# A change to a kernel

A Trainium2 kernel in raw Bass. Each change is traced through the code before it is run; then its result is given, and at the end why.

## The inputs

From the reference program:

~~~python
kernel_name = 'mk_conv_attn_hybrid_d2_conv_nhwc256_r2_813df9'
~~~

The reference program's inputs, by name, type and shape:

~~~text
x: float32 [2, 32, 32, 128]
L0_conv_qkv_w: float32 [128, 384]
L0_conv_qkv_b: float32 [384]
L0_conv_rpb: float32 [8, 13, 13]
L0_conv_proj_w: float32 [128, 128]
L0_conv_proj_b: float32 [128]
L0_conv_g1_w: float32 [128, 32]
L0_conv_g1_b: float32 [32]
L0_conv_g2_w: float32 [32, 1]
L0_conv_g2_b: float32 [1]
L0_conv_ln_g: float32 [128]
L0_conv_ln_b: float32 [128]
L1_attn_Wt: float32 [128, 32]
L1_attn_Wx: float32 [128, 32]
L1_attn_bh: float32 [32]
L1_attn_Wa: float32 [32, 1]
L1_attn_ba: float32 [1]
L1_ffn_gate_w: float32 [128, 8]
L1_ffn_gate_b: float32 [8]
L1_ffn_w1: float32 [8, 128, 512]
L1_ffn_b1: float32 [8, 512]
L1_ffn_w2: float32 [8, 512, 128]
L1_ffn_b2: float32 [8, 128]
~~~

## The kernel

This version passes the check below. Parts that the changes do not touch are left out, as marked.

~~~python
from contextlib import ExitStack
import numpy as np
import concourse.bass as bass
from concourse import mybir
F32 = mybir.dt.float32
I32 = mybir.dt.int32
U32 = mybir.dt.uint32
ALU = mybir.AluOpType
ACT = mybir.ActivationFunctionType
AX = mybir.AxisListType.X
P = 128
B, HT, WD, C = 2, 32, 32, 128
NT = B * HT * WD
L = HT * WD
ROWS = P // WD
NB = NT // P
BPI = NB // B
KW_ = 7
HALO = KW_ // 2
NH, HD = 8, 16
HP = 32
NG = 4
TOP, INNER, BOTTOM = range(3)
KEY_ROWS = (ROWS + 4, ROWS + 2 * HALO, ROWS + 4)
KEYS = tuple(rows * WD for rows in KEY_ROWS)
# ... lines 26 to 28 left out
VB = 12
NR = 2 * NB
RPI = NR // B
RS = 16
BS = RS // 2
U = 32
DEPTH = 4
GH = C // 4
QPG = P // U
CH = 8
NE, FF = 8, 512
FC = FF // P
# ... lines 41 to 45 left out
HL = L // 2
BPH = BPI // 2
T = NB * CH
BIG = 1e30
FLT_MAX = float(np.finfo(np.float32).max)
SCALE = float(HD) ** -0.5
# ... lines 52 to 68 left out
def value_tokens(n):
    img, k = divmod(n, VB)
    return img * L + ((0, P, L - 2 * P, L - P)[k] if k < 4 else WD + (k - 4) * P)
def chunks_before(rho):
    return sum(CHUNKS[kind_of(p // 2)] for p in range(rho))
# ... lines 74 to 81 left out
class Chain:
# ... lines 83 to 88 left out
    def end(self):
        self.eng.sem_clear(self.sem)
        self.n = 0
# ... lines 92 to 96 left out
def rsqrt_turn(nc, link, y, half, w):
    link(nc.vector.tensor_tensor(w, y, half, ALU.mult))
    link(nc.vector.tensor_tensor(w, w, y, ALU.mult))
    link(nc.vector.scalar_tensor_tensor(y, w, 1.5, y, ALU.subtract, ALU.mult))
def rsqrt_one(nc, link, y, half, w):
    link(nc.vector.tensor_scalar(w.bitcast(I32), half.bitcast(I32), 1, None, ALU.arith_shift_right))
    link(nc.vector.tensor_scalar(y.bitcast(I32), w.bitcast(I32), -1.0, float(0x5F3759DF - (1 << 22) - (1 << 31)), ALU.mult, ALU.add))
    for _ in range(3):
# ... lines 105 to 111 stand in the diff
class Group:
    def __init__(self, block, half, first, units):
        self.block, self.half, self.first, self.units = block, half, first, units
# ... lines 115 to 120 stand in the diff
def tiles_of_unit(u):
    g = GROUPS[GROUP_AT[u]]
    k = u - g.first
    base = g.block * U
    if g.half is None:
        return [(c * L, 0, L, base + c * CH + k, k, c) for c in range(QPG)]
# ... lines 127 to 134 stand in the diff
    return BEGIN[rho]
def turn_step(rho, c):
    return begin(rho) + 4 + c
def values_step(rho):
    return begin(rho) + 4 + CHUNKS[kind_of(rho // 2)]
def sums_step(j):
# ... lines 141 to 143 left out
def project_step(j):
    t = values_step(2 * j + 1) + 3
    while t - 9 in PEND:
        t += 1
    return t
def round_at(t, step):
    return next((rho for rho in range(RS, NR) if step(rho) == t), None)
# ... lines 151 to 153 left out
    return next(((rho, c) for rho in range(RS, NR) for c in range(CHUNKS[kind_of(rho // 2)])
                 if turn_step(rho, c) == t), None)
# ... lines 156 to 172 left out
def program(nc, cst_d, xT_d, x_d, top_d, inner_d, bottom_d, w1_d, w2_d, b2_d, xbuf_d, out_d):
    with ExitStack() as ctx:
        def sb(name, shape, dt=F32):
            return ctx.enter_context(nc.sbuf_tensor(name, shape, dt))
        def sem(name):
            return ctx.enter_context(nc.semaphore(name))
        cst = sb("cst", [P, CST_COLS])
        def c_(name, lo=0, hi=None):
            a, b = CST[name]
            return cst[:, a + lo:(a + hi if hi is not None else b)]
        xT = sb("xT", [P, NT])
        x_one = sb("x_one", [P, NB, C + 1])
        x_all = x_one[:, :, 0:C]
        y_all = sb("y_all", [P, NB, C])
        gate = sb("gate", [P, NB])
# ... lines 188 to 190 left out
        kT = conv[:, 2 * L:3 * L]
        vals = conv[:, 3 * L:3 * L + VB * NH * HP].rearrange("p (n h d) -> p n h d", n=VB, h=NH)
        ring = [front[:, i * QPG * L:(i + 1) * QPG * L] for i in range(DEPTH)]
# ... lines 194 to 233 left out
        k4 = sb("k4", [P, NT])
        q4 = sb("q4", [P, B * L // QPG])
# ... lines 236 to 247 left out
        lnh = sb("lnh", [P, NB])
        lny = sb("lny", [P, NB])
        lnw = sb("lnw", [P, NB])
# ... lines 251 to 267 left out
        ps = ctx.enter_context(nc.psum_tensor("ps", [P, 8 * 512], F32))
        def bank(i, lo=0, hi=512):
            return ps[:, 512 * i + lo:512 * i + hi]
# ... lines 271 to 274 left out
        q_done, k_done, v_done, g1_done = sem("q_done"), sem("k_done"), sem("v_done"), sem("g1_done")
        q_ready, k_ready, v_ready, g1_ready = sem("q_ready"), sem("k_ready"), sem("v_ready"), sem("g1_ready")
        gz_done, gt_ready = sem("gz_done"), sem("gt_ready")
        s_done, n_ready, p_ready, pt_done = sem("s_done"), sem("n_ready"), sem("p_ready"), sem("pt_done")
        ptd_ready, pta_ready, pv_done = sem("ptd_ready"), sem("pta_ready"), sem("pv_done")
        ots_ready, z_done, rz_ready, zt_done = sem("ots_ready"), sem("z_done"), sem("rz_ready"), sem("zt_done")
        otn_ready, proj_done, y_ready = sem("otn_ready"), sem("proj_done"), sem("y_ready")
# ... lines 282 to 285 left out
        ln_scale, ln_rows, ln_last = sem("ln_scale"), sem("ln_rows"), sem("ln_last")
        t_ready = [sem(f"t_ready{i}") for i in range(4)]
        tT_done, tT_ready = sem("tT_done"), sem("tT_ready")
        k4_done, k4_ready, q4_done, q4_ready = sem("k4_done"), sem("k4_ready"), sem("q4_done"), sem("q4_ready")
        pool_sums, dve_sums, h_ready, h_used = sem("pool_sums"), sem("dve_sums"), sem("h_ready"), sem("h_used")
# ... lines 291 to 295 left out
        ld_xe, ld_xr = [sem(f"ld_xe{i}") for i in range(4)], [sem(f"ld_xr{i}") for i in range(2)]
        xeT_done, xeT_ready = sem("xeT_done"), sem("xeT_ready")
        w1_done, h_out = sem("w1_done"), sem("h_out")
        w2_done, ye_ready, y_out = sem("w2_done"), sem("ye_ready"), sem("y_out")
        ge_ready, prb_ready, b2w_ready, dest_ready = sem("ge_ready"), sem("prb_ready"), sem("b2w_ready"), sem("dest_ready")
        out_st = sem("out_st")
# ... lines 302 to 308 stand in the diff
        def act_turned(rho, c):
            return chunks_before(rho) - rho + (1 if c == 0 else 2)
        def turn_bank(rho, c):
            return 4 + (chunks_before(rho) + c) % 2
        def probs_before(rho, c):
            t = turn_step(rho, c)
            return turn_uses(t) + (t in ROWS_STEPS)
        def main_before(p, half):
            t = PEND[p] + 3 + half
# ... lines 318 to 324 stand in the diff
                return (0, HL) if n < 6 else (0, 0)
            if g.block < BPI:
                return (0, L) if n < 2 else (0, HL)
            return (0, L) if n < 2 else (0, HL) if n == 2 else (0, 0)
        def slot_bank(k):
# ... lines 330 to 333 left out
        block = ctx.enter_context(nc.Block())
        @block.sync
        def _(sp):
# ... lines 337 to 344 left out
            sp.dma_start(x_all[:, :, :], x_d.rearrange("(n p) c -> p n c", p=P)).then_inc(ld_x, 16)
# ... lines 346 to 348 left out
            for past, table in ((2, bottom_d), (RPI, top_d), (RPI + 2, bottom_d)):
                sp.wait_ge(n_ready, NG * past)
# ... lines 351 to 362 left out
            sp.wait_ge(h_used, T)
            for i in range(2):
                sp.wait_ge(scattered[i], 16 * NB // 2)
            def fetch(to, lo, hi, c0, c1, done):
                src = xbuf_d[lo * P:hi * P, c0:c1].rearrange("(n p) c -> p n c", p=P)
                sp.dma_start(to[:, lo:hi, :], src).then_inc(done, 16)
# ... lines 369 to 375 left out
            for i in range(2):
                sp.wait_ge(t2_st[i], 16 * NB // 2)
        @block.gpsimd
        def _(pool):
# ... lines 380 to 390 left out
            def scale_rows(n, lo, hi):
                pool.wait_ge(ln_scale, n)
                for j in range(lo, hi):
                    last = nc.gpsimd.tensor_scalar(y_all[:, j, :], y_all[:, j, :], mvs[:, j, 0:1], lny[:, j:j + 1],
                                                   ALU.subtract, ALU.mult)
                chain(last)
                chain.end()
            def weigh_rows(name, op, lo, hi, done=False):
                rows = y_all[:, lo:hi, :]
                last = nc.gpsimd.tensor_tensor(rows, rows, c_(name)[:, None, :].broadcast_to([P, hi - lo, C]), op)
                if done:
                    last.then_inc(ln_rows, 1)
                else:
                    chain(last)
                    chain.end()
            def normal_rows(n, lo, hi):
                pool.wait_ge(ln_last, n)
                for j in range(lo, hi):
                    last = nc.gpsimd.tensor_scalar(x_all[:, j, :], y_all[:, j, :], mvs[:, j, 0:1], lny[:, j:j + 1],
                                                   ALU.subtract, ALU.mult)
                last.then_inc(t_ready[lo // 4], 1)
            pool.wait_ge(ld_rest, 16)
            scale_rows(1, 0, 4)
# ... lines 414 to 430 stand in the diff
                        last = nc.gpsimd.tensor_scalar(ring[u % DEPTH][:, at + lo:at + hi],
                                                       k4[:, img * L + k0 + lo:img * L + k0 + hi], q4[:, m:m + 1],
                                                       1.0, ALU.add, ALU.mult)
                last.then_inc(pool_sums, 1)
            def normed(p):
                r = rec[p % 2]
                pool.wait_ge(sy_ready, p + 1)
                nc.gpsimd.tensor_scalar(r[:, 0:C], r[:, C:2 * C], mv[:, 0:1], sy[:, :], ALU.subtract,
                                        ALU.mult).then_inc(xn_ready, 1)
            def scatter(i):
                pool.wait_ge(slot_ready, i + 1)
                if i == 0:
                    pool.wait_ge(blank_st, 16)
# ... lines 444 to 457 stand in the diff
                if rows_8 + 2 <= t < rows_8 + 6:
                    scale_rows(3, t - rows_8 + 6, t - rows_8 + 7)
                if t == rows_8 + 6:
                    weigh_rows("lng", ALU.mult, 8, 12)
                if t == rows_8 + 7:
                    weigh_rows("lnb", ALU.add, 8, 12, done=True)
                if rows_8 + 10 <= t < rows_8 + 14:
# ... lines 465 to 491 left out
            for i in range(2):
                pool.wait_ge(t2_st[i], 16 * NB // 2)
# ... lines 494 to 500 left out
        def _(pe):
            pe.wait_ge(ld_cst, 16)
            def query_key_rows(w, i, to, done):
                nc.tensor.matmul(bank(to), c_(w), xT[:, i * 512:(i + 1) * 512], start=True, stop=True).then_inc(done, 1)
# ... lines 505 to 509 left out
            def value_rows(group, to):
                for n in range(4):
                    at = value_tokens(4 * group + n)
# ... lines 513 to 528 left out
            def score(rho, g, to):
                j, r = divmod(rho, 2)
                img, at = divmod(j, BPI)
                k0, n = first_key(j), KEYS[kind_of(j)]
# ... lines 533 to 535 left out
            def scores(rho):
                if rho:
                    pe.wait_ge(n_ready, NG * rho)
# ... lines 539 to 541 left out
            def score_pair(rho, pair):
                pe.wait_ge(n_ready, NG * rho + 2 * pair)
# ... lines 544 to 546 left out
            def turn_probs(rho, c):
                j, r = divmod(rho, 2)
                if c == 0:
                    pe.wait_ge(p_ready, NG * (rho + 1))
                if c >= 2:
                    pe.wait_ge(pta_ready, act_turned(rho, 0))
                elif rho:
                    past = CHUNKS[kind_of((rho - 1) // 2)] - 2 + c
                    if past == 1:
                        pe.wait_ge(ptd_ready, rho)
                    else:
                        pe.wait_ge(pta_ready, act_turned(rho - 1, past))
                for g in range(NG):
                    last = nc.tensor.transpose(bank(turn_bank(rho, c), g * P, (g + 1) * P),
                                               prob[rho % 3][:, g, c * P:(c + 1) * P], c_("ident"))
                last.then_inc(pt_done, 1)
# ... lines 563 to 580 left out
            def values(rho):
                pe.wait_ge(ptd_ready, rho + 1)
                pe.wait_ge(pta_ready, act_turned(rho, 0 if CHUNKS[kind_of(rho // 2)] == 2 else 2))
# ... lines 584 to 586 left out
            def values_late(t, rho):
                chunks = CHUNKS[kind_of(rho // 2)]
                if rho == RS:
                    pe.wait_ge(ots_ready, BS)
# ... lines 591 to 600 left out
            def sums(j):
                pe.wait_ge(ots_ready, j + 1)
                if j:
                    pe.wait_ge(y_ready, j)
                else:
                    pe.wait_ge(ld_rest, 16)
                    pe.wait_ge(gt_ready, 1)
                head_sums(j).then_inc(z_done, 1)
# ... lines 609 to 613 left out
            def sums_late(t, j):
                pe.wait_ge(sixth_read, sixth_reads(values_step(2 * j + 1)) + 1)
                if j == BS:
                    pe.wait_ge(y_ready, BS)
# ... lines 618 to 624 left out
            def spread(j):
                pe.wait_ge(rz_ready, j + 1)
                spread_sums(j).then_inc(zt_done, 1)
# ... lines 628 to 636 left out
            def project(j):
                pe.wait_ge(otn_ready, j + 1)
                project_heads(j).then_inc(proj_done, 1)
# ... lines 640 to 642 left out
            def turn_tokens(half, to):
                pe.wait_ge(t_ready[half], (1, 2, 4, 4)[half])
                for k in range(4):
                    last = nc.tensor.transpose(bank(to, k * P, (k + 1) * P), x_all[:, 4 * half + k, :], c_("ident"))
                last.then_inc(tT_done, 1)
            def key_half(half, to):
                pe.wait_ge(tT_ready, half + 1)
                nc.tensor.matmul(bank(to), c_("wx4"), xT[:, half * 512:(half + 1) * 512],
                                 start=True, stop=True).then_inc(k4_done, 1)
            def query_columns(half, to):
                pe.wait_ge(tT_ready, half + 1)
                by4 = xT[:, half * HL:(half + 1) * HL].rearrange("p (m g) -> p g m", g=QPG)
                for g in range(QPG):
                    last = nc.tensor.matmul(bank(to, 0, P)[g * U:(g + 1) * U, :], c_("wt"), by4[:, g, :],
                                            start=True, stop=True)
                last.then_inc(q4_done, 1)
# ... lines 659 to 662 left out
            pe.wait_ge(k_ready, 1)
# ... lines 664 to 670 left out
            pe.wait_ge(k_ready, 2)
            pe.wait_ge(v_ready, 3)
            pe.wait_ge(pads_ready, 1)
            for rho in range(RS):
                if rho + 1 < RS:
                    scores(rho + 1)
                if rho >= 3 and rho % 2:
                    project((rho - 3) // 2)
                if rho:
                    values(rho - 1)
# ... lines 681 to 702 stand in the diff
                if half == 0:
                    pe.wait_ge(h_ready, t + 1)
                    if t == 0:
                        pe.wait_ge(q4_ready, 1)
                    if t == g.first and leasts_before(n) > 0:
                        pe.wait_ge(least_ready, leasts_before(n))
                tiles = tiles_of_unit(t)
                for at, _, keys, _, row, c in (tiles if keys_whole(t) else tiles[half * QPG:(half + 1) * QPG]):
                    to, at = (half, at + half * HL) if keys_whole(t) else (n % 2, at)
# ... lines 712 to 714 left out
                if half:
                    last.then_inc(h_used, 1)
# ... lines 717 to 736 left out
            def logits(t, p):
                misc_free(t)
                nc.tensor.matmul(bank(7, NH, NH + NE), xnT[:, :], c_("gate"), start=True, stop=True).then_inc(misc_done, 1)
            def counts(t, p):
                pe.wait_ge(oh_ready, p + 1)
                misc_free(t)
                at = bank(7, NH + NE, NH + 2 * NE)
                nc.tensor.matmul(at, c_("tri"), oh[:, :], start=True, stop=False)
                nc.tensor.matmul(at, ones[:, :], osum[:, :], start=False, stop=True).then_inc(misc_done, 1)
# ... lines 746 to 752 stand in the diff
                        pe.wait_ge(k_ready, 3)
                        pe.wait_ge(q4_ready, 2)
                    if rho == RPI + 3:
                        pe.wait_ge(q_ready, 8)
                    if rho == RPI + 4:
                        pe.wait_ge(k_ready, 4)
                    score_pair(rho, 0)
# ... lines 760 to 771 stand in the diff
                if t == ENTRY:
                    pe.wait_ge(n_ready, NG * (RPI + 3))
                    query_key_rows("wqe", 3, 2, q_done)
                    query_key_rows("wqo", 3, 3, q_done)
                if t == ENTRY + 3:
                    pe.wait_ge(n_ready, NG * (RPI + 4))
                    query_key_rows("wk", 3, 2, k_done)
                if t in ROWS_STEPS:
                    if turn_uses(t):
                        pe.wait_ge(turn_copied, turn_uses(t))
                    value_rows(3 + ROWS_STEPS.index(t), 4).then_inc(turn_done, 1)
                j = block_at(t, sums_step)
                if j is not None:
                    sums_late(t, j)
                j = block_at(t, spread_step)
                if j is not None:
                    spread_late(t, j)
                j = block_at(t, project_step)
                if j is not None:
# ... lines 791 to 799 stand in the diff
                    turn_tokens(2, 3)
                if t == KEYS_2:
                    key_half(2, 2)
                    query_columns(2, 3)
                if t == rows_15 + 2:
                    pe.wait_ge(q4_ready, 3)
# ... lines 806 to 808 left out
                if t == rows_15 + 4:
                    pe.wait_ge(q4_ready, 4)
# ... lines 811 to 865 left out
            pe.wait_ge(misc_read, misc_uses(END))
# ... lines 867 to 875 left out
        def _(act):
            act.wait_ge(small_ready, 1)
            def query_rows(img, i, r, frm):
                act.wait_ge(q_done, 4 * img + 2 * i + r + 1)
                nc.scalar.activation(q_par[r][:, i * 512:(i + 1) * 512], bank(frm), ACT.Identity,
                                     bias=sbq[:, r:r + 1], scale=SCALE).then_inc(q_ready, 1)
            def soften(rho, gs):
                j, r = divmod(rho, 2)
                n = KEYS[kind_of(j)]
                for g in gs:
                    act.wait_ge(n_ready, NG * rho + g + 1)
                    p = prob[rho % 3][:, g, 0:n]
                    nc.scalar.activation(p, p, ACT.Exp, bias=mn[rho % 3][:, g:g + 1],
                                         scale=-1.0).then_inc(p_ready, 1)
            def turned(rho, c):
                act.wait_ge(pt_done, chunks_before(rho) + c + 1)
                if c == 0 and rho >= 2:
                    act.wait_ge(pv_done, rho - 1)
                nc.scalar.activation(pts[rho % 2][:, c, :], bank(turn_bank(rho, c)), ACT.Copy).then_inc(pta_ready, 1)
            def heads_out(j):
                act.wait_ge(pv_done, 2 * j + 2)
                if j >= 2:
                    act.wait_ge(otn_ready, j - 1)
                nc.scalar.activation(ots[j % 2][:, :], bank(6, 0, 2 * P), ACT.Copy).then_inc(ots_ready, 1)
            def tokens_out(half, frm):
                act.wait_ge(tT_done, half + 1)
                nc.scalar.activation(xT[:, half * 512:(half + 1) * 512], bank(frm), ACT.Copy).then_inc(tT_ready, 1)
            def keys_out(half, frm):
                act.wait_ge(k4_done, half + 1)
                nc.scalar.activation(k4[:, half * 512:(half + 1) * 512], bank(frm), ACT.Copy).then_inc(k4_ready, 1)
# ... lines 906 to 911 left out
            nc.scalar.activation(g1, bank(7), ACT.Relu, bias=c_("bg1")).then_inc(g1_ready, 1)
            for rho in range(RS):
                if rho >= 2 and rho % 2 == 0:
                    heads_out((rho - 2) // 2)
                if rho == 0:
                    act.wait_ge(gz_done, 1)
                    nc.scalar.activation(gt[:, :].rearrange("p (g k) -> p k g", g=NG),
                                         bank(7, 0, NB).rearrange("p (k g) -> p k g", g=NG), ACT.Tanh,
                                         bias=hg2b[:, :], scale=0.5).then_inc(gt_ready, 1)
# ... lines 921 to 943 stand in the diff
                lo = 0
                if GROUPS[FINAL[p]].half is not None:
# ... lines 946 to 954 stand in the diff
                rho = round_at(t - 2, begin)
                if rho is not None:
                    soften(rho, (0, 1))
                rho = round_at(t - 3, begin)
                if rho is not None:
                    soften(rho, (2, 3))
            def turned_slots(q):
                for i in range(2):
                    act.wait_ge(xeT_done, 2 * q + i + 1)
                    n, at = (3 - i) * P, (5 * q + 3 * i) * P
                    nc.scalar.activation(xeT[:, at:at + n], bank(4 + i, 0, n), ACT.Copy).then_inc(xeT_ready, 1)
            def rectified(e):
                if e >= 2:
                    act.wait_ge(w2_done, (e - 2) // 2 * 5 + (2 if e % 2 == 0 else 5))
                for c in range(FC):
                    act.wait_ge(w1_done, FC * e + c + 1)
                    nc.scalar.activation(h[e % 2][:, c, :], bank(c, 0, CAP), ACT.Relu,
                                         bias=c_("b1", e * FC + c, e * FC + c + 1)).then_inc(h_out, 1)
# ... lines 973 to 987 left out
        def _(dve):
            link = Chain(dve, dve_chain)
            dve.wait_ge(ld_cst, 16)
            nc.vector.tensor_scalar(sbq[:, :], cst[:, CST["bqe"][0]:CST["bqo"][1]], SCALE, None,
                                    ALU.mult).then_inc(small_ready, 1)
            nc.vector.tensor_scalar(hg2b[:, :], c_("g2b"), 0.5, None, ALU.mult)
            def key_rows(i, frm):
                dve.wait_ge(k_done, i + 1)
                at = i % 2 * 512
                nc.vector.tensor_scalar(kT[:, at:at + 512], bank(frm), c_("bk"), None, ALU.add).then_inc(k_ready, 1)
            def query_rows(i, r, frm):
                dve.wait_ge(q_done, 2 * i + r + 1)
                at = i % 2 * 512
                nc.vector.tensor_scalar(q_par[r][:, at:at + 512], bank(frm), SCALE, sbq[:, r:r + 1], ALU.mult,
                                        ALU.add).then_inc(q_ready, 1)
            def value_rows(group, frm):
                img, n = divmod(4 * group, VB)
                return nc.vector.tensor_tensor(vals[:, n:n + 4, :, 0:HD],
                                               bank(frm).rearrange("p (n h d) -> p n h d", n=4, h=NH),
                                               c_("bv").rearrange("p (h d) -> p h d", h=NH)[:, None, :, :].broadcast_to(
                                                   [P, 4, NH, HD]), ALU.add).then_inc(v_ready, 1)
            def bias_score(rho, g, frm):
# ... lines 1010 to 1012 left out
                if g == 0 and 3 <= rho < RS + 3:
                    dve.wait_ge(pt_done, chunks_before(rho - 2))
                if g == 0 and rho >= RS + 3:
                    dve.wait_ge(turn_done, probs_before(rho - 3, CHUNKS[kind_of((rho - 3) // 2)] - 1) + 1)
                nc.vector.tensor_tensor_reduce(out=prob[rho % 3][:, g, 0:n], in0=bank(frm, 0, n),
                                               in1=btab[kind][:, 2 * g + r, :], scale=-1.0, scalar=3e38,
                                               op0=ALU.add, op1=ALU.min,
                                               accum_out=mn[rho % 3][:, g:g + 1]).then_inc(n_ready, 1)
# ... lines 1021 to 1024 left out
            def bias_pair(rho, pair):
                dve.wait_ge(pair_done, 2 * (rho - RS) + pair + 1)
                for g in range(2 * pair, 2 * pair + 2):
                    bias_score(rho, g, 2 + g % 2)
            def turned(rho):
                dve.wait_ge(pt_done, chunks_before(rho) + 2)
# ... lines 1031 to 1043 left out
            def inverse(j):
                dve.wait_ge(z_done, j + 1)
                if j >= 2:
                    dve.wait_ge(zt_done, j - 1)
                link(nc.vector.reciprocal(bank(7, 0, NH), bank(7, 0, NH)))
                spread_inverse(j).then_inc(rz_ready, 1)
                link.end()
# ... lines 1051 to 1059 left out
            def scaled(j):
                dve.wait_ge(zt_done, j + 1)
                dve.wait_ge(ots_ready, j + 1)
                if j >= 2:
                    dve.wait_ge(proj_done, j - 1)
                scale_heads(j).then_inc(otn_ready, 1)
# ... lines 1066 to 1071 left out
            def gated(j):
                dve.wait_ge(proj_done, j + 1)
                gate_heads(j).then_inc(y_ready, 1)
# ... lines 1075 to 1080 left out
            def row_stats(lo, hi):
                for j in range(lo, hi):
                    last = nc.vector.bn_stats(bns[:, j, :], y_all[:, j, :])
                link(last)
                for j in range(lo, hi):
                    last = nc.vector.bn_aggr(mvs[:, j, :], bns[:, j, :])
                link(last)
                link.end()
            def scale(lo, hi, half, w):
                a = slice(lo, hi)
                link(nc.vector.tensor_scalar(half, mvs[:, a, 1], 1e-5, 0.5, ALU.add, ALU.mult))
                rsqrt_start(nc, link, lny[:, a], half, w)
                for _ in range(2):
                    rsqrt_turn(nc, link, lny[:, a], half, w)
            def scale_late(t, lo, hi):
                if misc_uses(t + 1):
                    dve.wait_ge(misc_done, misc_uses(t + 1))
                scale(lo, hi, bank(7, 32, 32 + hi - lo), bank(7, 48, 48 + hi - lo))
                dve.sem_inc(scratch_read, 1)
            def normal_rows(to, lo, hi):
                for j in range(lo, hi):
                    last = nc.vector.tensor_scalar(to[:, j, :], y_all[:, j, :], mvs[:, j, 0:1], lny[:, j:j + 1],
                                                   ALU.subtract, ALU.mult)
                link(last)
                link.end()
            def weigh_rows(lo, hi):
                rows = y_all[:, lo:hi, :]
                link(nc.vector.tensor_tensor(rows, rows, c_("lng")[:, None, :].broadcast_to([P, hi - lo, C]), ALU.mult))
                link(nc.vector.tensor_tensor(rows, rows, c_("lnb")[:, None, :].broadcast_to([P, hi - lo, C]), ALU.add))
                link.end()
# ... lines 1111 to 1121 left out
            for rho in range(RS):
# ... lines 1123 to 1143 left out
                if rho == 8:
                    dve.wait_ge(y_ready, 3)
                    row_stats(0, 3)
                if rho == 9:
                    dve.wait_ge(y_ready, 4)
                    row_stats(3, 4)
                    scale(0, 4, lnh[:, 0:4], lnw[:, 0:4])
                    dve.sem_inc(ln_scale, 1)
                    link.end()
                if rho == 10:
                    dve.wait_ge(ln_rows, 1)
                    row_stats(0, 4)
                if rho == 11:
# ... lines 1157 to 1184 stand in the diff
                        last = nc.vector.tensor_scalar(ring[u % DEPTH][:, at + lo:at + keys],
                                                       ps[:, base + k0 + lo:base + k0 + keys], q4[:, m:m + 1], None, ALU.add)
                last.then_inc(dve_sums, 1)
            def least(n):
                g = GROUPS[n]
                p = g.block
                dve.wait_ge(h_used, g.last + 1)
                if g.half == 0:
                    k = p % BPI
                    nc.vector.tensor_tensor_reduce(out=pmh[:, k, :], in0=bank(n % 2), in1=c_("ba").broadcast_to([P, HL]),
                                                   scale=-1.0, scalar=3e38, op0=ALU.add, op1=ALU.min,
# ... lines 1196 to 1199 left out
                if g.half == 1:
                    link(nc.vector.tensor_tensor_reduce(out=pm[:, HL:L], in0=bank(n % 2), in1=c_("ba").broadcast_to([P, HL]),
                                                        scale=-1.0, scalar=3e38, op0=ALU.add, op1=ALU.min,
# ... lines 1203 to 1207 left out
                nc.vector.tensor_tensor_reduce(out=pm[:, :], in0=ps[:, 0:L], in1=c_("ba").broadcast_to([P, L]),
                                               scale=-1.0, scalar=3e38, op0=ALU.add, op1=ALU.min,
# ... lines 1210 to 1216 left out
            def attended(t, p):
# ... lines 1218 to 1227 left out
                dve.sem_inc(sixth_read, 1)
# ... lines 1229 to 1234 left out
            def normed(p):
                r = rec[p % 2]
                rsqrt_one(nc, link, sy[:, :], sv[:, :], sw[:, :])
                dve.sem_inc(sy_ready, 1)
# ... lines 1239 to 1243 left out
            def route(t, p):
# ... lines 1245 to 1251 left out
                dve.sem_inc(oh_ready, 1)
                link(nc.vector.tensor_scalar(rec[p % 2][:, 2 * C:2 * C + NE], lg, mx[:, :], None, ALU.subtract))
                dve.sem_inc(misc_read, 1)
                link.end()
            def slotted(t, p):
# ... lines 1257 to 1265 left out
                dve.sem_inc(slot_ready, 1)
                link(nc.vector.scalar_tensor_tensor(osum[:, :], oha, ohw[:, :], osum[:, :], ALU.is_equal, ALU.add))
                dve.sem_inc(misc_read, 1)
                link.end()
            def tokens_out(half, frm):
                dve.wait_ge(tT_done, half + 1)
                nc.vector.tensor_copy(xT[:, half * 512:(half + 1) * 512], bank(frm)).then_inc(tT_ready, 1)
# ... lines 1273 to 1287 stand in the diff
                if t == KEYS_2:
                    keys_out(2, 2)
                    dve.wait_ge(q4_done, 3)
                    nc.vector.tensor_scalar(q4[:, 2 * P:3 * P], bank(3, 0, P), c_("bh"), None, ALU.add).then_inc(q4_ready, 1)
                if t == rows_15 + 2:
                    tokens_out(3, 3)
                if t == rows_15 + 3:
                    dve.wait_ge(q4_done, 4)
                    nc.vector.tensor_scalar(q4[:, 3 * P:4 * P], bank(3, 0, P), c_("bh"), None, ALU.add).then_inc(q4_ready, 1)
# ... lines 1297 to 1300 left out
                for u in sums_at(t):
                    key_query_sums(u)
                rho = round_at(t, begin)
                if rho is not None:
                    if rho in (RPI, NR - 2):
                        dve.wait_ge(ld_edge, 48 if rho == RPI else 64)
                    bias_pair(rho, 0)
# ... lines 1308 to 1319 stand in the diff
                if t == ENTRY + 3:
                    key_rows(3, 2)
                if t in ROWS_STEPS:
                    dve.wait_ge(turn_done, turn_uses(t) + 1)
                    dve.wait_ge(pv_done, RPI)
                    value_rows(3 + ROWS_STEPS.index(t), 4)
                    dve.wait_ge(v_ready, 4 + ROWS_STEPS.index(t))
                    dve.sem_inc(turn_copied, 1)
# ... lines 1328 to 1348 left out
                if p is not None:
                    turned_normed(t)
                p = query_block(t, 9)
                if p is not None:
                    route(t, p)
# ... lines 1354 to 1378 stand in the diff
                if t == rows_8 + 1:
                    scale_late(t, 8, 12)
                    dve.sem_inc(ln_scale, 1)
                    link.end()
                if t == rows_8 + 8:
                    dve.wait_ge(ln_rows, 3)
                    row_stats(8, 12)
                if t == rows_8 + 9:
                    scale_late(t, 8, 12)
                    dve.sem_inc(ln_last, 1)
                    link.end()
                if t == rows_12:
# ... lines 1391 to 1393 left out
                    dve.sem_inc(ln_scale, 1)
                    link.end()
                if t == rows_12 + 4:
                    dve.wait_ge(ln_rows, 4)
                    row_stats(12, 14)
                    scale_late(t, 12, 14)
                    dve.sem_inc(ln_last, 1)
                    link.end()
                if t == rows_14:
# ... lines 1403 to 1405 left out
                    dve.sem_inc(ln_scale, 1)
                    link.end()
                if t == rows_14 + 2:
                    dve.wait_ge(ln_rows, 5)
                    row_stats(14, 15)
                    scale_late(t, 14, 15)
                    dve.sem_inc(ln_last, 1)
# ... lines 1413 to 1419 left out
                if t == rows_15 + 1:
# ... lines 1421 to 1425 left out
                    dve.sem_inc(t_ready[3], 1)
            def weights(half):
# ... lines 1428 to 1433 left out
                dve.sem_inc(prb_ready, 1)
                link.end()
            def slots_out(e):
# ... lines 1437 to 1439 left out
                for group in groups:
                    for k in group:
                        dve.wait_ge(w2_done, group[-1] + 1)
                        nc.vector.scalar_tensor_tensor(ye[:, k, :], slot_bank(k), prb[:, k:k + 1], b2w[:, k, :],
                                                       ALU.mult, ALU.add).then_inc(ye_ready, 1)
# ... lines 1445 to 1452 left out
                    nc.vector.tensor_tensor(y, fill[:, 0:n, :], xr[:, group[0]:group[0] + n, 0:C],
                                            ALU.add).then_inc(y_out, n)
# ... lines 1455 to 1460 left out
def _layouts(i):
# ... lines 1462 to 1479 left out
    parts = {
        "wqe": heads(qkv[:, :C], 0), "wqo": heads(qkv[:, :C], 1), "wk": qkv[:, C:2 * C], "wv": qkv[:, 2 * C:],
        "g1w": a["L0_conv_g1_w"], "bqe": col(heads(qb[None, :C], 0)), "bqo": col(heads(qb[None, :C], 1)),
        "bk": col(qb[C:2 * C]), "bv": rows(qb[2 * C:]), "ident": np.eye(P, dtype=f), "bg1": col(np.tile(a["L0_conv_g1_b"], NG)),
        "g2w": g2.reshape(P, NG), "g2b": rows(a["L0_conv_g2_b"]), "proj": proj.reshape(P, 2 * C),
        "sel": sel.reshape(P, NG), "lng": rows(a["L0_conv_ln_g"]),
        "lnb": rows(a["L0_conv_ln_b"]), "wt": a["L1_attn_Wt"], "wx4": np.tile(a["L1_attn_Wx"], (1, QPG)),
        "wa": wa.reshape(P, 2 * U), "gate": a["L1_ffn_gate_w"], "gateb": rows(a["L1_ffn_gate_b"]),
        "b1": b1.reshape(P, NE * FC),
        "bh": col(np.tile(a["L1_attn_bh"], QPG)), "ba": rows(a["L1_attn_ba"]),
# ... lines 1490 to 1496 left out
    for j in (0, 1, BPI - 1):
        kind, r0 = kind_of(j), ROWS * j
        k0 = first_key(j) // WD
# ... lines 1500 to 1527 left out
~~~

## The check

Each version is built for the chip and then run in the instruction-level simulator with its race detector on. The run must end, and the outputs must be finite and agree with the reference within bounds. A version can fail by a data race, a semaphore race, a deadlock, NaN or inf, wrong values, a read of memory that it has not written, or a refusal by the build. The simulator fills memory that was never written with NaN and refuses most reads of bytes that still belong to an earlier tile.

## Change 1, to the kernel above

~~~diff
--- before.py
+++ after.py
@@ -105,7 +105,6 @@
         link(nc.vector.tensor_scalar(w, y, y, half, ALU.mult, ALU.mult))
         link(nc.vector.tensor_scalar(y, w, 1.5, y, ALU.subtract, ALU.mult))
 BEGIN = dict(zip(range(RS, NR), [2, 4] + [6 + 3 * k for k in range(12)] + [42, 44]))
-FIRST = -5
 ROWS_STEPS = (3, 4, 5)
 ENTRY = 8
 KEYS_1, TOKENS_2, KEYS_2 = 1, 46, 47
@@ -115,6 +114,7 @@
         self.last = first + units - 1
 GROUPS = [Group(0, 0, 0, CH // 2), Group(0, 1, CH // 2, CH // 2)] + [Group(p, None, CH * p, CH) for p in range(1, NB)]
 NEW_KEYS = [0, CH // 2, T // 2]
+BIASED = (0, CH // 2)
 GROUP_AT = [n for n, g in enumerate(GROUPS) for _ in range(g.units)]
 FINAL = {g.block: n for n, g in enumerate(GROUPS) if g.half != 0}
 PEND = [GROUPS[FINAL[p]].last for p in range(NB)]
@@ -127,8 +127,10 @@
     return [(n * HL, g.half * HL, HL, base + n % QPG * CH + 2 * k + n // QPG, 2 * k + n // QPG, n % QPG)
             for n in range(2 * QPG)]
 def sums_at(t):
-    gate = lambda u: FIRST if u < NEW_KEYS[1] else KEYS_1 if u < NEW_KEYS[2] else project_step(NB - 1) + 5
-    return [u for u in range(T) if max(u - DEPTH + 1, gate(u)) == t]
+    gate = lambda u: KEYS_1 if u < NEW_KEYS[2] else project_step(NB - 1) + 5
+    return [u for u in range(NEW_KEYS[1] + 1, T) if max(u - DEPTH + 1, gate(u)) == t]
+def summed(u):
+    return u + 1 - sum(k <= u for k in BIASED)
 def leasts_before(n):
     return n if GROUPS[n].half is None or (n and GROUPS[n - 1].half is None) else n - 1
 def begin(rho):
@@ -302,7 +304,7 @@
         dve_chain, pool_chain = sem("dve_chain"), sem("pool_chain")
         END = T + 14
         rows_8, rows_12, rows_14, rows_15 = (project_step(j) + 1 for j in (11, 13, 14, 15))
-        SCALES = (FIRST + 3, FIRST + 4, rows_8 + 1, rows_8 + 9, rows_12, rows_12 + 4, rows_14, rows_14 + 2,
+        SCALES = (0, 0, rows_8 + 1, rows_8 + 9, rows_12, rows_12 + 4, rows_14, rows_14 + 2,
                   rows_15, rows_15 + 1)
         def scales_before(t):
             return sum(a < t for a in SCALES)
@@ -318,7 +320,10 @@
             return turn_uses(t) + (t in ROWS_STEPS) + (1 if turn_at(t) else 0)
         def keys_whole(u):
             return GROUPS[GROUP_AT[u]].half is None
-        KEYS_NEEDED = [1, 2, 4]
+        KEYS_NEEDED = {BIASED[0] + 1: 1, BIASED[1] + 1: 2, T // 2: 4}
+        def keys_bank(u):
+            g = GROUPS[GROUP_AT[u]]
+            return 2 * 512 if g.block >= BPI or g.half == 0 else 4 * 512
         def pool_part(u, n):
             g = GROUPS[GROUP_AT[u]]
             if g.half is not None:
@@ -414,17 +419,16 @@
             weigh_rows("lng", ALU.mult, 0, 4)
             weigh_rows("lnb", ALU.add, 0, 4, done=True)
             normal_rows(1, 0, 4)
-            scale_rows(2, 4, 7)
-            weigh_rows("lng", ALU.mult, 4, 7)
-            weigh_rows("lnb", ALU.add, 4, 7, done=True)
+            scale_rows(2, 4, 6)
+            weigh_rows("lng", ALU.mult, 4, 6)
+            weigh_rows("lnb", ALU.add, 4, 6, done=True)
             def key_query_sums(u):
-                g = GROUPS[GROUP_AT[u]]
-                img, half = g.block // BPI, g.half
+                img = GROUPS[GROUP_AT[u]].block // BPI
                 if u >= DEPTH:
                     pool.wait_ge(h_used, u - DEPTH + 1)
-                if u in NEW_KEYS:
-                    pool.wait_ge(k4_ready, KEYS_NEEDED[NEW_KEYS.index(u)])
-                    pool.wait_ge(q4_ready, KEYS_NEEDED[NEW_KEYS.index(u)])
+                if u in KEYS_NEEDED:
+                    pool.wait_ge(k4_ready, KEYS_NEEDED[u])
+                    pool.wait_ge(q4_ready, KEYS_NEEDED[u])
                 for n, (at, k0, keys, m, _, _) in enumerate(tiles_of_unit(u)):
                     lo, hi = pool_part(u, n)
                     if lo < hi:
@@ -444,14 +448,16 @@
                 nc.gpsimd.indirect_dma_start(xbuf_d, bass.IndirectOffsetOnAxis(ap=slots[i % 2][:, :], axis=0),
                                              rec[i % 2][:, :], None, bounds_check=NE * CAP - 1,
                                              oob_is_err=False).then_inc(scattered[i % 2], 16)
-            for t in range(FIRST, END):
+            key_query_sums(1)
+            key_query_sums(2)
+            normal_rows(2, 4, 6)
+            key_query_sums(3)
+            for t in range(KEYS_1, END):
                 p = query_block(t, 12)
                 if p is not None:
                     scatter(p)
                 for u in sums_at(t):
                     key_query_sums(u)
-                if t == FIRST + 2:
-                    normal_rows(2, 4, 7)
                 p = query_block(t, 6)
                 if p is not None:
                     normed(p)
@@ -681,22 +687,26 @@
                 turn_probs(rho, 0)
                 if rho >= 2 and rho % 2 == 0:
                     sums((rho - 2) // 2)
-                if rho == RS - 1:
-                    pe.wait_ge(n_ready, NG * RS)
+                turn_probs(rho, 1)
+                if rho == RS - 2:
+                    pe.wait_ge(n_ready, NG * (RS - 1) + 1)
                     turn_tokens(0, 0)
-                turn_probs(rho, 1)
                 if rho >= 2 and rho % 2 == 0:
                     spread((rho - 2) // 2)
                 if CHUNKS[kind_of(rho // 2)] > 2:
                     turn_probs(rho, 2)
+            pe.wait_ge(n_ready, NG * RS)
+            query_columns(0, 1)
             values(RS - 1)
-            query_columns(0, 1)
+            key_half(0, 2)
+            sums(BS - 1)
+            query_key_rows("wqe", 2, 3, q_done)
+            spread(BS - 1)
+            pe.wait_ge(pta_ready, chunks_before(RS) - RS)
+            query_key_rows("wqo", 2, 4, q_done)
+            project(BS - 1)
             pe.wait_ge(ptd_ready, RS)
-            pe.wait_ge(pta_ready, chunks_before(RS) - RS)
-            key_half(0, 5)
-            query_key_rows("wqe", 2, 2, q_done)
-            query_key_rows("wqo", 2, 3, q_done)
-            query_key_rows("wk", 2, 4, k_done)
+            query_key_rows("wk", 2, 5, k_done)
             def energies(t, half):
                 n = GROUP_AT[t]
                 g = GROUPS[n]
@@ -746,7 +756,7 @@
             def keep_clock(n):
                 for _ in range(n):
                     nc.tensor.matmul(bank(3, 0, P), c_("ident"), c_("tri"), start=True, stop=True)
-            for t in range(FIRST, END):
+            for t in range(END):
                 rho = round_at(t, begin)
                 if rho is not None:
                     if rho == RPI:
@@ -760,12 +770,6 @@
                 rho = round_at(t - 1, begin)
                 if rho is not None:
                     score_pair(rho, 1)
-                if t == FIRST:
-                    sums(BS - 1)
-                if t == FIRST + 1:
-                    spread(BS - 1)
-                if t == FIRST + 2:
-                    project(BS - 1)
                 rho = round_at(t, values_step)
                 if rho is not None:
                     values_late(t, rho)
@@ -791,9 +795,10 @@
                     project_late(t, j)
                 if t == KEYS_1:
                     pe.wait_ge(q_ready, 6)
-                    turn_tokens(1, 2)
-                    query_columns(1, 3)
-                    pe.wait_ge(dve_sums, NEW_KEYS[1])
+                    turn_tokens(1, 3)
+                    pe.wait_ge(dve_sums, summed(NEW_KEYS[1] - 1))
+                    query_columns(1, 2)
+                    pe.wait_ge(k_ready, 3)
                     key_half(1, 5)
                 if t == TOKENS_2:
                     pe.wait_ge(n_ready, NG * NR)
@@ -921,23 +926,30 @@
                 if rho + 1 < RS:
                     soften(rho + 1, (0, 1))
                 turned(rho, 0)
-                if rho == RS - 1:
-                    tokens_out(0, 0)
                 if rho + 1 < RS:
                     soften(rho + 1, (2, 3))
+                if rho == RS - 2:
+                    tokens_out(0, 0)
                 if CHUNKS[kind_of(rho // 2)] > 2:
                     turned(rho, 2)
-            heads_out(BS - 1)
             act.wait_ge(q4_done, 1)
             nc.scalar.activation(q4[:, 0:P], bank(1, 0, P), ACT.Identity, bias=c_("bh")).then_inc(q4_ready, 1)
-            keys_out(0, 5)
-            query_rows(1, 0, 0, 2)
-            query_rows(1, 0, 1, 3)
-            act.wait_ge(k_done, 3)
-            nc.scalar.activation(kT[:, 0:512], bank(4), ACT.Identity, bias=c_("bk")).then_inc(k_ready, 1)
+            heads_out(BS - 1)
             def hidden_units(t):
-                act.wait_ge(pool_sums, t + 1)
-                act.wait_ge(dve_sums, t + 1)
+                if t in BIASED:
+                    n = BIASED.index(t) + 1
+                    act.wait_ge(k4_done, n)
+                    act.wait_ge(q4_ready, n)
+                    if t >= DEPTH:
+                        act.wait_ge(h_used, t - DEPTH + 1)
+                    for at, k0, keys, m, _, _ in tiles_of_unit(t):
+                        last = nc.scalar.activation(ring[t % DEPTH][:, at:at + keys],
+                                                    ps[:, keys_bank(t) + k0:keys_bank(t) + k0 + keys], ACT.Tanh,
+                                                    bias=q4[:, m:m + 1])
+                    last.then_inc(h_ready, 1)
+                    return
+                act.wait_ge(pool_sums, summed(t))
+                act.wait_ge(dve_sums, summed(t))
                 nc.scalar.activation(ring[t % DEPTH], ring[t % DEPTH], ACT.Tanh).then_inc(h_ready, 1)
             def soften_main(p):
                 act.wait_ge(least_ready, FINAL[p] + 1)
@@ -946,9 +958,14 @@
                     lo = HL
                     nc.scalar.activation(pm[:, 0:HL], pmh[:, p % BPI, :], ACT.Exp, bias=nmin[:, :], scale=-1.0)
                 nc.scalar.activation(pm[:, lo:L], pm[:, lo:L], ACT.Exp, bias=nmin[:, :], scale=-1.0).then_inc(pm_ready, 1)
-            for t in range(FIRST, END):
-                if 0 <= t < T:
+            for t in range(END):
+                if t < T:
                     hidden_units(t)
+                if t == 0:
+                    query_rows(1, 0, 0, 3)
+                    query_rows(1, 0, 1, 4)
+                    act.wait_ge(k_done, 3)
+                    nc.scalar.activation(kT[:, 0:512], bank(5), ACT.Identity, bias=c_("bk")).then_inc(k_ready, 1)
                 p = query_block(t, 2)
                 if p is not None:
                     soften_main(p)
@@ -1157,28 +1174,20 @@
                     scale(0, 4, lnh[:, 0:4], lnw[:, 0:4])
                     dve.sem_inc(ln_last, 1)
                     link.end()
-                if rho == 14:
+                if rho == 13:
                     dve.wait_ge(y_ready, 6)
                     row_stats(4, 6)
-                if rho == 15:
-                    dve.wait_ge(y_ready, 7)
-                    row_stats(6, 7)
-                    scale(4, 7, lnh[:, 4:7], lnw[:, 4:7])
+                if rho == 14:
+                    scale(4, 6, lnh[:, 4:6], lnw[:, 4:6])
                     dve.sem_inc(ln_scale, 1)
                     link.end()
             def key_query_sums(u):
-                g = GROUPS[GROUP_AT[u]]
-                img, half = g.block // BPI, g.half
                 if u >= DEPTH:
                     dve.wait_ge(h_used, u - DEPTH + 1)
-                if u in NEW_KEYS:
-                    dve.wait_ge(k4_ready, KEYS_NEEDED[NEW_KEYS.index(u)])
-                    dve.wait_ge(q4_ready, KEYS_NEEDED[NEW_KEYS.index(u)])
-                base = 5 * 512 if img == 0 else 2 * 512
-                if half is None and img == 0:
-                    base -= HL
-                if half == 1 and img == 0:
-                    base -= HL
+                if u in KEYS_NEEDED:
+                    dve.wait_ge(k4_ready, KEYS_NEEDED[u])
+                    dve.wait_ge(q4_ready, KEYS_NEEDED[u])
+                base = keys_bank(u)
                 for n, (at, k0, keys, m, _, _) in enumerate(tiles_of_unit(u)):
                     lo = pool_part(u, n)[1]
                     if lo < keys:
@@ -1273,15 +1282,37 @@
             def keys_out(half, frm):
                 dve.wait_ge(k4_done, half + 1)
                 nc.vector.tensor_copy(k4[:, half * 512:(half + 1) * 512], bank(frm)).then_inc(k4_ready, 1)
-            for t in range(FIRST, END):
+            keys_out(0, 2)
+            inverse(BS - 1)
+            dve.wait_ge(ln_rows, 2)
+            dve.wait_ge(y_ready, 7)
+            row_stats(4, 7)
+            scaled(BS - 1)
+            key_query_sums(1)
+            gated(BS - 1)
+            dve.wait_ge(y_ready, BS)
+            row_stats(7, 8)
+            scale_late(0, 4, 8)
+            dve.sem_inc(ln_last, 1)
+            link.end()
+            normal_rows(y_all, 6, 8)
+            key_query_sums(2)
+            weigh_rows(6, 8)
+            row_stats(6, 8)
+            key_query_sums(3)
+            scale_late(0, 6, 8)
+            link.end()
+            normal_rows(x_all, 6, 8)
+            dve.sem_inc(t_ready[1], 1)
+            for t in range(KEYS_1, END):
                 for half in range(2):
                     p = query_block(t - 1, 2 + half)
                     if p is not None:
                         turned_main(p, half)
                 if t == KEYS_1:
-                    tokens_out(1, 2)
+                    tokens_out(1, 3)
                     dve.wait_ge(q4_done, 2)
-                    nc.vector.tensor_scalar(q4[:, P:2 * P], bank(3, 0, P), c_("bh"), None, ALU.add).then_inc(q4_ready, 1)
+                    nc.vector.tensor_scalar(q4[:, P:2 * P], bank(2, 0, P), c_("bh"), None, ALU.add).then_inc(q4_ready, 1)
                     keys_out(1, 5)
                 if t == TOKENS_2:
                     tokens_out(2, 3)
@@ -1308,12 +1339,6 @@
                 rho = round_at(t - 1, begin)
                 if rho is not None:
                     bias_pair(rho, 1)
-                if t == FIRST:
-                    inverse(BS - 1)
-                if t == FIRST + 1:
-                    scaled(BS - 1)
-                if t == FIRST + 2:
-                    gated(BS - 1)
                 if t == ENTRY:
                     query_rows(3, 0, 2)
                     query_rows(3, 1, 3)
@@ -1354,25 +1379,6 @@
                 p = query_block(t, 10)
                 if p is not None:
                     slotted(t, p)
-                if t == FIRST:
-                    dve.wait_ge(ln_rows, 2)
-                    row_stats(4, 7)
-                    scale(4, 7, lnh[:, 4:7], lnw[:, 4:7])
-                    dve.sem_inc(ln_last, 1)
-                    link.end()
-                if t == FIRST + 3:
-                    dve.wait_ge(y_ready, BS)
-                    row_stats(7, 8)
-                    scale_late(t, 7, 8)
-                    link.end()
-                    normal_rows(y_all, 7, 8)
-                if t == FIRST + 4:
-                    weigh_rows(7, 8)
-                    row_stats(7, 8)
-                    scale_late(t, 7, 8)
-                    link.end()
-                    normal_rows(x_all, 7, 8)
-                    dve.sem_inc(t_ready[1], 1)
                 if t == rows_8:
                     dve.wait_ge(misc_read, misc_uses(t))
                     row_stats(8, 12)
~~~

### Trace

1. The hunks, in order.
 - Constants: `FIRST` goes. `BIASED = (0, 4)` is added, since CH=8. T=16*8=128, so `NEW_KEYS` is [0, 4, 64].
 - `sums_at` starts at unit 5, and `summed` is new.
 - `SCALES` gets (0, 0). `KEYS_NEEDED` becomes {1:1, 5:2, 64:4}. `keys_bank` is new.
 - Pool: the second row group is 4..6 instead of 4..7, units 1, 2, 3 come before the loop, and the loop starts at 1.
 - PE: `turn_tokens(0, 0)` moves to rho 14. The tail is reordered over banks 1 to 5. KEYS_1 uses banks 3, 2, 5.
 - ACT: `tokens_out(0, 0)` moves to rho 14. Units 0 and 4 are read straight from PSUM with a bias.
 - DVE: statistics move to rho 13 and 14. A straight-line prologue replaces the FIRST steps.

2. Unit counts. `summed(1)`=1, `summed(3)`=3, `summed(5)`=4, `summed(127)`=126. Pool and DVE increment once for each of 1, 2, 3, 5, 6, and so on, so ACT's waits match. `sums_at(2)` gives u=5 (max(2, 1)), and u=4 appears nowhere. Unit 64 keeps its later gate. Consistent.

3. Key banks. Units 0..3 use 2*512 + k0 with k0=0, which is bank 2, written by `key_half(0, 2)`. Units 4..7 use 4*512+512, which is bank 5, written by `key_half(1, 5)`. Block 1 uses 4*512, and DVE's share starts at HL, again bank 5, as the old 5*512-HL gave. Image 1 stays at 2*512.

4. Biased unit on ACT. Eight tiles of 512 fill `ring[0]`, 4096 columns. The bias is `q4[:, m:m + 1]`, which already carries `bh`; tanh(k+q) is the same sum as before. ACT waits `q4_ready` n and `k4_done` n, so both operands exist. For t=4 it waits `h_used` 1 before reusing slot 0. An activation may read PSUM and take a per-partition SBUF bias.

5. Can `turn_tokens(0, 0)` at rho 14 overwrite live scores? It waits `n_ready` 61, which is group 0 of round 15 consumed. The bank choice inside `scores` is not printed; bank 0 for group 0 fits. Its data wait is `t_ready[0]` 1, from Pool's `normal_rows(1, 0, 4)`, which depends on DVE work before rho 13. `tokens_out(0, 0)` overwrites xT 0:512 earlier. Visible later readers of the old xT, `query_key_rows(…, 2, …)`, the `query_key_rows` calls for 3 at ENTRY and ENTRY + 3, and value groups 3 to 5, use columns from 1024 on.

6. Can PE's new wait at rho 14 deadlock? `spread(6)` now sits behind `n_ready` 61. If DVE ran `scaled(6)` before `bias_score(15, 0)`, it would need that spread first. The DVE loop order is left out. `turn_probs(14, 1)` and `sums(6)` are issued before the wait, so a DVE that goes through `turned(14)` or `inverse(6)` first is served. ACT needs `n_ready` 62 for `soften(15, (0, 1))` even before `turned(14, 0)`, which favours early bias. No printed line shows a cycle.

7. PE tail. `n_ready` 64 frees banks 0 to 3. `query_columns(0, 1)`, `key_half(0, 2)` and wqe in bank 3 follow. With chunks 2, 3×6, 2 per block, chunks_before(15)=42, so ACT reads bank 4 for c=0 and DVE bank 5 for c=1. wqo into bank 4 follows the full `pta_ready`; wk into bank 5 follows `ptd_ready` 16. Both are closed.

8. Run the handshakes after the loop. PE: `values(15)`, keys, `sums(7)` waiting `ots_ready` 8. ACT: q4 after `q4_done` 1, then `heads_out(7)` after `pv_done` 16, then unit 0. DVE: `keys_out(0, 2)`, `inverse(7)`, `ln_rows` 2 from Pool after `ln_scale` 2 at rho 14, `scaled(7)`, unit 1, `gated(7)` after `proj_done` 8. PE's `project(7)` needs `otn_ready` 8, given before unit 1. Every wait has an earlier source.

9. Row statistics. Rows 4 and 5 get their first scaling from Pool and their second from `scale_late(0, 4, 8)`. Rows 6 and 7 get their first there and their second from `scale_late(0, 6, 8)`. Pool's `normal_rows(2, 4, 6)` waits `ln_last` 2 and reads columns 4:6 of mvs and lny, while DVE afterwards writes only 6:8. `t_ready[1]` gets one increment from Pool and one from DVE, and PE waits for 2. Two `scale_late` calls match two zeros in `SCALES` for every t≥1.

10. Bank 7 scratch. DVE uses it after `gated(7)`, hence after PE's `project(7)`. PE's next later-phase work passes KEYS_1, which waits `t_ready[1]` 2, incremented after both scratch uses. Ordered.

11. KEYS_1. `turn_tokens(1, 3)` follows `q_ready` 6, so ACT has read banks 3 and 4. `query_columns(1, 2)` follows `dve_sums` 3; ACT's unit 0 precedes those q_ready increments on ACT's strict FIFO. `key_half(1, 5)` follows `k_ready` 3. At rho 16 the `q4_ready` 2 wait covers DVE's bank 2 read before `score_pair`.

12. Can ACT and DVE read one bank together? Unit 0 on ACT and `keys_out(0, 2)` or unit 1 on DVE all read bank 2, gated alike by `k4_done` 1; nothing orders them against each other. Unit 4 and `keys_out(1, 5)` do likewise on bank 5. The Trainium skill's PSUM page says simultaneous ScalarE and VectorE reads of one bank and quadrant raise a collision on silicon. The old code made DVE wait for ACT's `k4_ready`. So on the chip this is a hazard. Both sides only read; no value depends on order in a byte-level model. Whether the simulator counts two reads as a conflict is not shown.

13. Ring aliasing: `front` is defined in left-out lines. The first writes still follow the finished rounds through `k4_done` 1, behind `values(15)` on PE.

14. Weighing. Counts, waits, banks and values close on the printed lines. The riskiest new access is the unordered read pair on bank 2. A checker that reports read against read makes this B; one that needs a write on one side finds none, because PE's next write there waits `dve_sums` 3 and `q_ready` 6. The unseen DVE order at rho 14 is a smaller risk. The forecast is a pass, with the read pair the main doubt.

Verdict before the run: it passes the check (chance of passing: 64 in 100).

### Result

The version failed with a data race.

~~~text
PsumBankConflict: PSUM bank conflict (core 0): Activation READ(ps) and the earlier DVE READ(ps) both use PSUM bank 2, partitions 0-31, and nothing orders them: the earlier instruction is DVE instruction #239 and engine Activation is only synchronized with DVE instructions through #238.
Prior Instruction I-5613 : DVE TensorCopy wait:S[k4_done]>=1 out=[dt.float32@k4_set:[[2048, 128], [1, 512]]] in=[dt.float32@ps_set+1024:[[4096, 128], [1, 512]]]  update:S[k4_ready]++1
Current Instruction I-4598 : ACT Activation wait:S[q4_ready]>=1 out=[dt.float32@front_set:[[16384, 128], [1, 512]]] in=[dt.float32@ps_set+1024:[[4096, 128], [1, 512]], dt.float32@q4_set:[[512, 128], [1, 1]], 1, 0] func=ActivationFunctionType.Tanh 
~~~

## Trying a fix

Step 12 found it: DVE #239, `keys_out(0, 2)`, and ACT's Tanh of unit 0 both read bank 2. ACT needs `k4_ready`; DVE's units 1 and 5 must wait for units 0 and 4, through `h_ready`. The same waits mend bank 5.

~~~diff
--- before.py
+++ after.py
@@ -939,5 +939,5 @@
                 if t in BIASED:
                     n = BIASED.index(t) + 1
-                    act.wait_ge(k4_done, n)
+                    act.wait_ge(k4_ready, n)
                     act.wait_ge(q4_ready, n)
                     if t >= DEPTH:
@@ -1188,4 +1188,6 @@
                     dve.wait_ge(k4_ready, KEYS_NEEDED[u])
                     dve.wait_ge(q4_ready, KEYS_NEEDED[u])
+                if u - 1 in BIASED:
+                    dve.wait_ge(h_ready, u)
                 base = keys_bank(u)
                 for n, (at, k0, keys, m, _, _) in enumerate(tiles_of_unit(u)):
~~~

ACT then reads bank 2 or 5 only after the DVE copy, and DVE returns to it only after ACT's last tile. Unit 0 needs nothing from DVE past `keys_out(0, 2)`. Unit 4 needs the prologue, KEYS_1 and `h_used` 1, and precedes `soften(16, (0, 1))`, so neither wait appears to close a cycle. The remaining risk is a fault of the reordered prologue that this stop hid, in bank choices or aliases on left-out lines. A pass is likelier than not. Chance of passing: 77 in 100.

The patched version passed the check.

The run confirms that `k4_ready` before ACT's reads and `h_ready` before DVE's sums leave no reported fault; the patched version was not run on a chip. This cures the fault and keeps ACT's biased read of PSUM. The price is order: DVE's units 1 and 5, and the DVE work behind them, wait for units 0 and 4. No run tested the bank 5 pair or either hunk alone.

## Why change 1 failed

The deciding rule is stated by the message and by the Trainium skill's PSUM page alike: two engines must not access one bank and quadrant together, reads against reads included.

Before change 1, ACT made the first copy itself, DVE's sums waited for its `k4_ready`, and the tanh read only `ring` in SBUF. On a chip, the page reports an error and mostly wrong data for colliding ScalarE and VectorE reads.

The trace in hindsight. Step 12 found the exact pair and then let it go. It wrote "Both sides only read; no value depends on order in a byte-level model. Whether the simulator counts two reads as a conflict is not shown." It had just cited the rule that two such reads collide, yet left open whether the check applies it. The check does, and since colliding readers can get wrong data, values on a chip do depend on the overlap, whatever a byte-level model shows. Step 14 went wrong by weighing the finding as a doubt.

Step 12 also named unit 4 against `keys_out(1, 5)` on bank 5. The message does not reach that pair; the patched version orders it by `k4_ready` 2, and orders DVE's unit 5 after unit 4 by `h_ready` 5.

Step 8 was right that every wait has an earlier source, but a wait on the matmul's count orders its two readers only against PE, not against each other. The recounts of steps 2, 3 and 7 hold.

To carry over. When a change makes ScalarE read a PSUM bank directly that VectorE also copies or reads, look for a wait between the two engines, since a shared wait on the matmul orders neither read against the other. Two unordered reads of one bank and quadrant by different engines count as a conflict.
